# A change to a kernel

A Trainium2 kernel in Tile for eight cores. Each change is traced through the code before it is run; then its result is given, and at the end why.

## The inputs

From the reference program:

~~~python
kernel_name = 'mk_conv_seq_d1_conv_nhwc768_a1ea62'
~~~

The reference program's inputs, by name, type and shape, before any split over the cores:

~~~text
x: bfloat16 [1, 48, 48, 768]
L0_conv_qkv_w: bfloat16 [768, 2304]
L0_conv_qkv_b: bfloat16 [2304]
L0_conv_proj_w: bfloat16 [768, 768]
L0_conv_proj_b: bfloat16 [768]
L0_conv_rel_pos_h: bfloat16 [95, 64]
L0_conv_rel_pos_w: bfloat16 [95, 64]
L0_conv_ln1_g: bfloat16 [768]
L0_conv_ln1_b: bfloat16 [768]
L0_conv_ln2_g: bfloat16 [768]
L0_conv_ln2_b: bfloat16 [768]
L0_conv_mlp_w1: bfloat16 [768, 3072]
L0_conv_mlp_b1: bfloat16 [3072]
L0_conv_mlp_w2: bfloat16 [3072, 768]
L0_conv_mlp_b2: bfloat16 [768]
~~~

## The kernel

This version passes the check below.

~~~python
from contextlib import ExitStack
import numpy as np
import ml_dtypes
import concourse.bass as bass
from concourse import mybir
BF = mybir.dt.bfloat16
F32 = mybir.dt.float32
AF = mybir.ActivationFunctionType
ALU = mybir.AluOpType
AX = mybir.AxisListType
P = 128
TOK = 288
NH = 12
C = 768
HID = 3072
NB = 96
SAFE = 70.0
GROUPS = [list(range(8))]
def input_shard_spec():
    return {"x": (None, ("core_a", "core_b", "hbm"), None, None)}
def _onehot():
    o = np.zeros((64, 18, 8, 16), np.float32)
    for t in range(18):
        for r in range(8):
            h = 6 * r + t // 3
            o[47 - h, t, r, :] = 1.0
    for j in range(16):
        o[48 + 15 - j, :, :, j] = 1.0
    return o.reshape(64, 18 * 128).astype(ml_dtypes.bfloat16)
def kernel(tc, ins, outs):
    nc = tc.nc
    I = {k.replace("L0_conv_", ""): v[(slice(None),) * len(v.shape)] for k, v in ins.items()}
    out_d = outs[0][:, :, :, :].flatten().rearrange("(n c) -> n c", c=C)
    x_d = I["x"].flatten().rearrange("(a p c) -> p a c", a=3, p=NB)
    oneh_d = nc.inline_tensor(_onehot(), name="onehot_keys")
    iden_d = nc.inline_tensor(np.eye(128, dtype=ml_dtypes.bfloat16), name="identity_bf16")
    st = ExitStack()
    cst = st.enter_context(tc.sbuf_pool(name="cst", bufs=1))
    print("sbuf remaining", nc.sbuf_bytes_remaining)
    ident = cst.tile([P, P], BF, name="ident")
    vecT = cst.tile([P, 72], F32, name="vecT")
    vecU = cst.tile([P, 42], F32, name="vecU")
    negh = cst.tile([P, 1], F32, name="negh")
    projw = cst.tile([P, 6, C], BF, name="projw")
    w1 = cst.tile([P, 6, HID], BF, name="w1")
    xb = cst.tile([NB, 3, C], F32, name="xb")
    attnT = cst.tile([P, 6, TOK], BF, name="attnT")
    elp = st.enter_context(tc.sbuf_pool(name="elp", bufs=1))
    offs = [0]
    def early(shape, name, dt=BF):
        n = int(np.prod(shape[1:])) * mybir.dt.size(dt)
        n = (n + 31) // 32 * 32
        t = elp.tile(shape, dt, name=name, offset=offs[0])
        offs[0] += n
        return t
    wqkv = early([P, 3, 3, 6, 256], "wqkv")
    xnT = early([P, 6, TOK], "xnT")
    kst = early([P, 6, TOK], "kst")
    xoff = offs[0]
    xsb = early([NB, 3, C], "xsb")
    pbb = early([NB, C], "pbb")
    vecr = early([30, P], "vecr")
    vecs = early([42, P], "vecs")
    relr = early([P, 2, 64], "relr")
    w2 = elp.tile([P, 24, C], BF, name="w2", offset=0)
    qh = elp.tile([P, 3, TOK], BF, name="qh", offset=36864)
    vh = elp.tile([P, 18, 65], BF, name="vh", offset=36864 + 1728)
    ats = ExitStack()
    atp = ats.enter_context(tc.sbuf_pool(name="atp", bufs=1))
    relT = atp.tile([64, 2, P], BF, name="relT")
    qaug = atp.tile([P, NH, 3, TOK], BF, name="qaug")
    kaugs = atp.tile([P, 2, 18, P], BF, name="kaugs")
    kaug = [kaugs[:, i] for i in range(2)]
    kgs = atp.tile([P, 6, 8, TOK], BF, name="kgs")
    vst = [atp.tile([NB, 3, 260], BF, name=f"vst{i}") for i in range(3)]
    vgs = atp.tile([P, 3, 18, 260], BF, name="vgs")
    attn = atp.tile([P, 3, C], BF, name="attn")
    wk = ats.enter_context(tc.sbuf_pool(name="wkA", bufs=2))
    nc.vector.memset(w1[:, 0, 0:512], 0.0)
    for a in (0, 1, 2):
        (nc.scalar if a == 1 else nc.sync).dma_start(out=xsb[:, a, :], in_=x_d[:, a, :])
    nc.scalar.preload_act_table(AF.Exp)
    nc.sync.dma_start(out=ident[:], in_=iden_d[:, :])
    wq_d = I["qkv_w"].rearrange("(k p) n -> p k n", p=P)
    def load_w(g, s):
        return nc.sync.dma_start(out=wqkv[:, g, s], in_=wq_d[:, :, s * C + g * 256:s * C + g * 256 + 256])
    load_w(0, 1)
    pid = nc.gpsimd.partition_id()
    rows = [("ln1_g", 18, 6), ("ln1_b", 24, 6), ("qkv_b", 0, 18), ("ln2_g", 30, 6), ("ln2_b", 36, 6),
            ("mlp_b2", 42, 6), ("mlp_b1", 48, 24)]
    for n, r0, k in rows[:3]:
        nc.scalar.dma_start(out=vecr[r0:r0 + k, :], in_=I[n].rearrange("(r c) -> r c", c=P))
    nc.gpsimd.memset(relr[:], 0.0)
    nc.gpsimd.memset(negh[:], -0.5)
    nc.gpsimd.dma_start(out=relr[0:53, 0, :], in_=I["rel_pos_h"][bass.ds(pid * 6, 53), :])
    nc.gpsimd.dma_start(out=relr[0:95, 1, :], in_=I["rel_pos_w"][:, :])
    load_w(0, 0)
    load_w(0, 2)
    for i in range(2):
        nc.sync.dma_start(out=kaug[i][64:128], in_=oneh_d[:, :].rearrange("p (t c) -> p t c", c=P))
    nc.sync.dma_start(out=pbb[:], in_=I["proj_b"].partition_broadcast(NB))
    for w_ in (1, 0, 2):
        load_w(1, w_)
    for n, r0, k in rows[3:]:
        nc.sync.dma_start(out=vecs[r0 - 30:r0 - 30 + k, :], in_=I[n].rearrange("(r c) -> r c", c=P))
    def after(dma, ins_):
        tc.add_manual_dep(dma.ins, ins_.ins.name, mybir.DependencyInfo(mybir.DependencyClass.Sync, mybir.DependencyReason.DATA),
                          reason="load later")
    EN = mybir.EngineType
    ms = ExitStack()
    ms.enter_context(tc.manual_schedule(engines={EN.PE, EN.DVE, EN.Activation}))
    ps = ExitStack()
    psS = ps.enter_context(tc.psum_pool(name="psS", bufs=2))
    psV = ps.enter_context(tc.psum_pool(name="psV", bufs=2))
    psM = ps.enter_context(tc.psum_pool(name="psM", bufs=2))
    qn = [0]
    def bank(dt=F32):
        qn[0] += 1
        cols = 512 if dt == F32 else 1024
        if qn[0] % 2:
            return psM.tile([P, cols], dt, name="mm", tag="mm")
        return psV.tile([P, cols], dt, name="pv", tag="pv")
    wide = [True]
    def mmtile(dt=F32, cols=512):
        if wide[0]:
            return bank(dt)
        return psM.tile([P, cols], dt, name="mm", tag="mm")
    def layernorm_stats(src):
        stt = wk.tile([NB, 2, 6], F32, name="stt", tag="stt", bufs=3)
        mv = wk.tile([NB, 2], F32, name="mv", tag="mv", bufs=3)
        rstd = wk.tile([NB, 1], F32, name="rstd", tag="rstd", bufs=3)
        for i in range(2):
            nc.vector.bn_stats(stt[:, i, :], src[:, i * 384:(i + 1) * 384])
        nc.vector.bn_aggr(mv[:], stt[:].rearrange("p a b -> p (a b)"))
        nc.vector.tensor_scalar(mv[:, 1:2], mv[:, 1:2], 1e-5, None, ALU.add)
        nc.gpsimd.tensor_tensor(rstd[:], mv[:, 1:2], negh[0:NB], ALU.pow)
        return mv, rstd
    def layernorm_apply(src, st_, y=None):
        if y is None:
            y = wk.tile([NB, C], BF, name="lny", tag="lny", bufs=3)
        nc.vector.tensor_scalar(y[:], src, st_[0][:, 0:1], st_[1][:], ALU.subtract, ALU.mult)
        return y
    def warm(n, cols=512):
        pw = psM.tile([P, 512], F32, name="mm", tag="mm")
        for _ in range(n):
            nc.tensor.matmul(pw[:, 0:cols], w1[:, 0, 0:P], w1[:, 0, 0:cols], start=True, stop=True)
    warm(17)
    xp = [psS.tile([P, 1024], F32, name="s", tag="s") for _ in range(2)]
    xpb = [t[:].bitcast(BF) for t in xp]
    def xslot(m):
        return xpb[m // 3][:, (m % 3) * TOK:(m % 3 + 1) * TOK]
    junk = projw[0:NB, 3, :]
    sm = wk.tile([NB, 4], F32, name="sm")
    mv2 = wk.tile([NB, 2], F32, name="mv", tag="mv", bufs=3)
    rs2 = wk.tile([NB, 1], F32, name="rstd", tag="rstd", bufs=3)
    nc.scalar.activation(junk, xsb[:, 2, :], AF.Identity, accum_out=sm[:, 0:1])
    nc.scalar.activation(junk, xsb[:, 2, :], AF.Square, accum_out=sm[:, 1:2])
    lns = [layernorm_stats(xsb[:, a, :]) for a in range(2)]
    ys = [layernorm_apply(xsb[:, 0, :], lns[0], projw[0:NB, 0, :])]
    nc.vector.tensor_scalar(mv2[:, 0:1], sm[:, 0:1], 1.0 / C, None, ALU.mult)
    nc.vector.tensor_scalar(sm[:, 2:3], sm[:, 1:2], 1.0 / C, 1e-5, ALU.mult, ALU.add)
    nc.vector.scalar_tensor_tensor(sm[:, 3:4], mv2[:, 0:1], mv2[:, 0:1], sm[:, 2:3], ALU.mult, ALU.subtract)
    nc.vector.tensor_scalar(mv2[:, 1:2], sm[:, 3:4], -1.0, 1e-5, ALU.mult, ALU.max)
    nc.gpsimd.tensor_tensor(rs2[:], mv2[:, 1:2], negh[0:NB], ALU.pow)
    lns.append((mv2, rs2))
    ys += [layernorm_apply(xsb[:, a, :], lns[a], projw[0:NB, a, :]) for a in (1, 2)]
    for a in range(3):
        for m in range(6):
            nc.tensor.transpose(xslot(m)[:, a * NB:(a + 1) * NB], ys[a][:, m * P:(m + 1) * P], ident[0:NB, 0:NB])
        if a == 1:
            pt0 = mmtile(BF, 1024)
            nc.tensor.transpose(pt0[:, 0:30], vecr[:], ident[0:30, 0:30])
            nc.vector.tensor_copy(vecT[:, 0:30], pt0[:, 0:30])
    pt = mmtile(BF, 1024)
    for i in range(2):
        nc.tensor.transpose(pt[0:64, i * P:(i + 1) * P], relr[:, i, :], ident[:])
    for m in (0, 3, 1, 4, 2, 5):
        if m < 3:
            nc.vector.tensor_scalar(xnT[:, m, :], xslot(m), vecT[:, 18 + m:19 + m], vecT[:, 24 + m:25 + m], ALU.mult, ALU.add)
        else:
            nc.scalar.activation(xnT[:, m, :], xslot(m), AF.Identity, bias=vecT[:, 24 + m:25 + m], scale=vecT[:, 18 + m:19 + m])
    nc.scalar.copy(relT[:].rearrange("p a b -> p (a b)"), pt[0:64, 0:256])
    for g in range(3):
        nc.gpsimd.memset(vst[g][:].rearrange("p a (h c) -> p a h c", c=65)[:, :, :, 64:65], 1.0)
    zsel = wk.tile([P, 106], BF, name="zsel", bufs=1)
    sst = wk.tile([P, 4], F32, name="sst", bufs=1)
    kall = wk.tile([P, 8], F32, name="kall", bufs=1)
    flag = wk.tile([1, 1], mybir.dt.int32, name="flag", bufs=1)
    sstb = wk.tile([P, 4], BF, name="sstb", bufs=1)
    smx = wk.tile([4, 1], BF, name="smx", bufs=1)
    mx = wk.tile([1, 4], F32, name="mx", bufs=1)
    ones = wk.tile([1, P], BF, name="ones", bufs=1)
    rjunk = wk.tile([P, 64], BF, name="rjunk", bufs=1)
    half = wk.tile([P, 4], F32, name="half", bufs=1)
    nc.gpsimd.memset(zsel[:], 0.0)
    nc.gpsimd.memset(zsel[0:64, 42:43], 1.0)
    nc.gpsimd.memset(zsel[64:128, 43:44], 1.0)
    nc.gpsimd.memset(sst[:], 0.0)
    nc.gpsimd.memset(ones[:], 1.0)
    nc.gpsimd.memset(half[:], 0.5)
    sq = wqkv[:, 0].rearrange("p a b c -> p (a b c)")[:, 0:12 * TOK].rearrange("p (s m t) -> p s m t", s=2, t=TOK)
    def squares(g):
        for e in range(2):
            q2 = qaug[0:64, 4 * g + e:4 * g + e + 3:2, 0, :]
            nc.vector.tensor_tensor(sq[64 * e:64 * e + 64, 0, 2 * g:2 * g + 2, :], q2, q2, ALU.mult)
        k2 = kst[:, 2 * g:2 * g + 2, :]
        nc.vector.tensor_tensor(sq[:, 1, 2 * g:2 * g + 2, :], k2, k2, ALU.mult)
    def norms():
        pn = mmtile()
        for s_ in range(2):
            for j in range(6):
                o = 42 - (32 * s_ + 2 * j)
                nc.tensor.matmul(pn[0:64, 0:TOK], zsel[:, o:o + 64], sq[:, s_, j, :], start=s_ + j == 0, stop=s_ + j == 6)
        nc.vector.tensor_reduce(sst[0:32, 0:1], pn[0:32, 0:TOK], AX.X, ALU.max)
        nc.vector.tensor_reduce(sst[32:64, 1:2], pn[32:64, 0:TOK], AX.X, ALU.max)
        for i_ in range(2):
            nc.scalar.activation(rjunk[:], relr[:, i_, :], AF.Square, accum_out=sst[:, 2 + i_:3 + i_])
        kx = wk.tile([P, 1], F32, name="kx", bufs=1)
        nc.gpsimd.tensor_copy(kx[:], sst[:, 1:2])
        n = cc.remote_dma_broadcast_einops(kall[:], kx[:], remote_sem=cc.sems[7], repeat="R p f -> S p (R f)")
        cc.wait_inc(cc.sems[7], n, acquire=[kall[:]])
    def norm_max1():
        nc.vector.tensor_reduce(sst[:, 1:2], kall[:], AX.X, ALU.max)
        nc.vector.tensor_copy(sstb[:], sst[:])
    def norm_max2():
        pt = mmtile(BF, 1024)
        nc.tensor.transpose(pt[0:4, 0:P], sstb[:], ident[:])
        nc.vector.tensor_reduce(smx[:], pt[0:4, 0:P], AX.X, ALU.max)
    def norm_max3():
        pt = mmtile(BF, 1024)
        nc.tensor.transpose(pt[0:1, 0:4], smx[:], ident[0:4, 0:4])
        nc.vector.tensor_copy(mx[:], pt[0:1, 0:4])
        nc.gpsimd.tensor_tensor(mx[:], mx[:], half[0:1], ALU.pow)
        nc.gpsimd.tensor_tensor(mx[:, 1:2], mx[:, 1:2], mx[:, 2:3], ALU.add)
        nc.gpsimd.tensor_tensor(mx[:, 1:2], mx[:, 1:2], mx[:, 3:4], ALU.add)
        nc.gpsimd.tensor_tensor(mx[:, 0:1], mx[:, 0:1], mx[:, 1:2], ALU.mult)
        nc.gpsimd.tensor_scalar(flag[:], mx[:, 0:1], SAFE, None, ALU.is_gt)
    cs = ExitStack()
    cc = cs.enter_context(tc.collective(replica_groups=GROUPS, sems=8,
                                        shared_outs=[kgs[:, p] for p in range(6)] + [vgs[:, g] for g in range(3)] + [kall[:]]))
    sK = {0: cc.sems[0], 1: cc.sems[1], 2: cc.sems[2], 3: cc.sems[2], 4: cc.sems[3], 5: cc.sems[3]}
    sV = [cc.sems[4], cc.sems[5], cc.sems[6]]
    def k_pair(p):
        g, o = p // 2, (p % 2) * P
        pk = mmtile()
        for k in range(6):
            nc.tensor.matmul(pk[:, 0:TOK], wqkv[:, g, 1, k, o:o + P], xnT[:, k, :], start=k == 0, stop=k == 5)
        nc.vector.tensor_scalar(kst[:, p, :], pk[:, 0:TOK], vecT[:, 6 + p:7 + p], 0.125, ALU.add, ALU.mult)
        return cc.remote_dma_broadcast_einops(kgs[:, p], kst[:, p, :], remote_sem=sK[p], repeat="R p f -> S p R f")
    def q_pair(p):
        g, o = p // 2, (p % 2) * P
        pq = mmtile()
        for k in (0, 3, 1, 4, 2, 5):
            nc.tensor.matmul(pq[:, 0:TOK], wqkv[:, g, 0, k, o:o + P], xnT[:, k, :], start=k == 0, stop=k == 5)
        for e in range(2):
            src = pq[64 * e:64 * e + 64, 0:TOK]
            b = vecT[64 * e:64 * e + 64, p:p + 1]
            if p == 1:
                nc.scalar.activation(qaug[0:64, 2 * p + e, 0, :], src, AF.Identity, bias=b)
            else:
                nc.vector.tensor_scalar(qaug[0:64, 2 * p + e, 0, :], src, b, None, ALU.add)
    def rel_pieces(h0):
        nh = 4
        qv = qaug[0:64, h0:h0 + nh, 0, :]
        if h0 < 8:
            rst = w1[0:48, 1 + h0 // 4, 0:nh * TOK].rearrange("p (h t) -> p h t", h=nh)
        else:
            rst = elp.tile([48, nh, TOK], BF, name="rst", offset=xoff)[:]
        out = []
        def height(r0):
            pr = mmtile()
            for r in range(r0, r0 + 2):
                o = (r - r0) * nh * 48
                nc.tensor.matmul(pr[64:112, o:o + nh * 48], relT[:, 0, r:r + 48], qv[:, :, r * 48:(r + 1) * 48], start=True, stop=True)
            dst = qaug[64:112, h0:h0 + nh, 0, r0 * 48:(r0 + 2) * 48].rearrange("p h (r w) -> p h r w", w=48)
            src = pr[64:112, 0:384].rearrange("p (r h w) -> p h r w", h=nh, w=48)
            (nc.scalar.copy if h0 == 0 and r0 != 2 else nc.vector.tensor_copy)(dst, src)
        def width(w0):
            pr = mmtile()
            for w in range(w0, w0 + 16):
                o = (w - w0) * nh * 6
                nc.tensor.matmul(pr[0:48, o:o + nh * 6], relT[:, 1, w:w + 48], qv[:, :, w::48], start=True, stop=True)
            dst = rst.rearrange("p h (r w) -> p h r w", w=48)[:, :, :, w0:w0 + 16]
            src = pr[0:48, 0:384].rearrange("p (w h r) -> p h r w", h=nh, r=6)
            (nc.scalar.copy if h0 == 0 and w0 == 16 else nc.vector.tensor_copy)(dst, src)
            if w0 == 32:
                for u in range(3):
                    nc.sync.dma_start(out=qaug[112:128, h0:h0 + nh, u, :], in_=rst[32 - 16 * u:48 - 16 * u])
        def versions():
            for h in range(h0, h0 + nh):
                nc.vector.tensor_copy(qaug[0:112, h, 1:3, :], qaug[0:112, h, 0:1, :].to_broadcast([112, 2, TOK]))
        for w0 in (0, 16, 32):
            out.append(lambda w0=w0: width(w0))
        for r0 in (0, 2):
            out.append(lambda r0=r0: height(r0))
        out.append(lambda: (height(4), versions()))
        return out
    vlast = [None] * 3
    def v_piece(g, a):
        pv = mmtile()
        for k in range(6):
            nc.tensor.matmul(pv[0:NB, 0:256], xnT[:, k, a * NB:(a + 1) * NB], wqkv[:, g, 2, k, :], start=k == 0, stop=k == 5)
        vlast[g] = (nc.scalar.copy if g == 0 else nc.vector.tensor_copy)(vst[g][:, a, :].rearrange("p (h c) -> p h c", c=65)[:, :, 0:64],
                                         pv[0:NB, 0:256].rearrange("p (h c) -> p h c", c=64))
    def v_send(g):
        n = 0
        for a in range(3):
            n += cc.remote_dma_broadcast_einops(vgs[:, g, a * 6:(a + 1) * 6, :], vst[g][:, a, :], remote_sem=sV[g],
                                                repeat="R (t j) c -> S (R j) t c", sizes=dict(t=6, j=16))
        cc.wait_inc(sV[g], n, acquire=[vgs[:, g]])
    def kwait(ps_, incs):
        cc.wait_inc(sK[ps_[0]], sum(incs), acquire=[kgs[:, p] for p in ps_])
    def reorder(h):
        ka = kaug[h % 2]
        src = kgs[64 * (h % 2):64 * (h % 2) + 64, h // 2].rearrange("p R (t j) -> p t R j", j=16)
        for i in range(3):
            nc.vector.tensor_copy(ka[0:64, 6 * i:6 * i + 6, :].rearrange("p t (R j) -> p t R j", j=16), src[:, 6 * i:6 * i + 6])
    pvs, ptiles, stiles = {}, {}, {}
    def score(i):
        h, r = divmod(i, 6)
        ka = kaug[h % 2]
        s = stiles[i] = psS.tile([P, 1024], F32, name="s", tag="s")
        for u in range(3):
            for hf in range(2):
                i6 = 2 * u + hf
                o = (i6 // 3) * 512 + (i6 % 3) * 144
                nc.tensor.matmul(s[:, o:o + 144], ka[:, 3 * r + u, :], qaug[:, h, u, hf * 144:hf * 144 + 144], start=True, stop=True)
    def expo(i):
        s = stiles.pop(i)
        p = ptiles[i] = wk.tile([P, 3, TOK], BF, name="p", tag="p", bufs=4)
        return nc.scalar.activation(p[:].rearrange("p a b -> p (a b)").rearrange("p (b c) -> p b c", b=2),
                                    s[:].rearrange("p (b c) -> p b c", b=2)[:, :, 0:432], AF.Exp)
    def pvmm(i):
        h, r = divmod(i, 6)
        if r == 0:
            pvs[h] = psV.tile([P, 512], F32, name="pv", tag="pv")
        pv, p = pvs[h], ptiles.pop(i)
        hg, ho = h // 4, (h % 4) * 65
        for u in range(3):
            for n, q0 in enumerate((0, 128, 160)):
                nc.tensor.matmul(pv[:, n * 65:n * 65 + 65], p[:, u, q0:q0 + 128], vgs[:, hg, 3 * r + u, ho:ho + 65],
                                 start=(r == 0 and u == 0 and n == 0), stop=(r == 5 and u == 2 and n == 2), skip_group_check=True)
        if r == 5:
            pv3 = pv[:, 0:195].rearrange("p (i c) -> p i c", c=65)
            rc = wk.tile([P, 3, 1], F32, name="rc", tag="rc")
            nc.vector.reciprocal(rc[:], pv3[:, :, 64:65])
            nc.vector.tensor_tensor(attn[:, :, h * 64:h * 64 + 64], pv3[:, :, 0:64], rc[:].to_broadcast([P, 3, 64]), ALU.mult)
    def attn_tr(m, pvb=False):
        pt = mmtile(BF, 1024) if m < 5 and not pvb else psV.tile([P, 1024], BF, name="pv", tag="pv")
        for i in range(2):
            nc.tensor.transpose(pt[:, i * P:(i + 1) * P], attn[:, i, m * P:(m + 1) * P], ident[:])
        nc.tensor.transpose(pt[:, 256:288], attn[96:128, 2, m * P:(m + 1) * P], ident[96:128, 96:128])
        nc.vector.tensor_scalar(attnT[:, m, :], pt[:, 0:TOK], vecT[:, 12 + m:13 + m], None, ALU.add)
    pps = {}
    def proj_mm(a, ks):
        if a not in pps:
            if a == 0:
                pps[a] = [psM.tile([P, 512], F32, name="mm", tag="mm") for _ in range(2)]
            else:
                t = psS.tile([P, 1024], F32, name="s", tag="s")
                pps[a] = [t[:, 0:512], t[:, 512:1024]]
        for k in ks:
            for n in range(2):
                nc.tensor.matmul(pps[a][n][0:NB, 0:384], attnT[:, k, a * NB:(a + 1) * NB], projw[:, k, n * 384:(n + 1) * 384],
                                 start=k == 0, stop=k == 5, skip_group_check=a == 0)
    def exact_attention():
        macc = wk.tile([P, 3, TOK], F32, name="macc", bufs=1)
        nm = wk.tile([1, 2, TOK], BF, name="nm", bufs=1)
        oacc = wk.tile([P, 3, 65], F32, name="oacc", bufs=1)
        mf = macc[:].rearrange("p a b -> p (a b)").rearrange("p (b c) -> p b c", b=2)
        def scores(e, r, shift):
            s_ = psS.tile([P, 1024], F32, name="s", tag="s")
            for i6 in range(6):
                u, hf = divmod(i6, 2)
                o = (i6 // 3) * 512 + (i6 % 3) * 144
                nc.tensor.matmul(s_[:, o:o + 144], kaugs[:].rearrange("p e t c -> p (e t c)")[:, bass.ds(e * 2304 + r * 384 + u * 128, 128)],
                                 qh[:, u, hf * 144:hf * 144 + 144],
                                 start=i6 % 3 == 0, stop=not shift and i6 % 3 == 2, skip_group_check=True)
            for i6 in range(6 if shift else 0):
                hf = i6 % 2
                o = (i6 // 3) * 512 + (i6 % 3) * 144
                for part in range(2):
                    nc.tensor.matmul(s_[:, o:o + 144], ones[:], nm[:, part, hf * 144:hf * 144 + 144],
                                     start=False, stop=part == 1 and i6 % 3 == 2, skip_group_check=True)
            return s_[:].rearrange("p (b c) -> p b c", b=2)[:, :, 0:432]
        def head(g, pp, e):
            pr = g * 2 + pp
            nc.vector.tensor_copy(qh[:].rearrange("p a b -> p (a b)"),
                                  qaug[:].rearrange("p h a b -> p (h a b)")[:, bass.ds(pr * (6 * TOK) + e * 3 * TOK, 3 * TOK)])
            nc.vector.tensor_copy(vh[:].rearrange("p (o t) c -> p o t c", o=1), vgs[:, bass.ds(g, 1), :, bass.ds(pp * 130 + e * 65, 65)])
            nc.vector.memset(macc[:], -3.0e38)
            nc.vector.memset(oacc[:], 0.0)
            with tc.For_i(0, 6) as r:
                nc.vector.tensor_tensor(mf, mf, scores(e, r, False), ALU.max)
            nc.vector.tensor_tensor(macc[:, 0, :], macc[:, 0, :], macc[:, 1, :], ALU.max)
            nc.vector.tensor_tensor(macc[:, 0, :], macc[:, 0, :], macc[:, 2, :], ALU.max)
            nc.gpsimd.partition_all_reduce(macc[:, 1, :], macc[:, 0, :], P, bass.bass_isa.ReduceOp.max)
            nc.vector.tensor_scalar(nm[:, 0, :], macc[0:1, 1, :], -1.0, None, ALU.mult)
            nc.vector.tensor_tensor(macc[0:1, 2, :], macc[0:1, 1, :], nm[:, 0, :], ALU.add)
            nc.vector.tensor_scalar(nm[:, 1, :], macc[0:1, 2, :], -1.0, None, ALU.mult)
            with tc.For_i(0, 6) as r:
                s3 = scores(e, r, True)
                p = wk.tile([P, 3, TOK], BF, name="p", tag="p", bufs=4)
                nc.scalar.activation(p[:].rearrange("p a b -> p (a b)").rearrange("p (b c) -> p b c", b=2), s3, AF.Exp)
                pv = psV.tile([P, 512], F32, name="pv", tag="pv")
                for u in range(3):
                    for n, q0 in enumerate((0, 128, 160)):
                        nc.tensor.matmul(pv[:, n * 65:n * 65 + 65], p[:, u, q0:q0 + 128],
                                         vh[:].rearrange("p t c -> p (t c)")[:, bass.ds(r * 195 + u * 65, 65)],
                                         start=u + n == 0, stop=u == 2 and n == 2, skip_group_check=True)
                nc.vector.tensor_tensor(oacc[:], oacc[:], pv[:, 0:195].rearrange("p (i c) -> p i c", c=65), ALU.add)
            rc = wk.tile([P, 3, 1], F32, name="rc", tag="rc")
            nc.vector.reciprocal(rc[:], oacc[:, :, 64:65])
            for i_ in range(3):
                nc.vector.tensor_scalar(attn[:, i_, bass.ds(pr * 128 + e * 64, 64)], oacc[:, i_, 0:64], rc[:, i_, :], None, ALU.mult)
        with tc.For_i(0, 3) as g:
            with tc.For_i(0, 2) as pp:
                for e in range(2):
                    nc.vector.tensor_copy(kaugs[0:64, e].rearrange("p t (R j) -> p t R j", j=16),
                                          kgs[64 * e:64 * e + 64, bass.ds(g * 2 + pp, 1)].rearrange("p o R (t j) -> p (o t) R j", j=16))
                with tc.For_i(0, 2) as e:
                    head(g, pp, e)
    kincs = {}
    def k_last(p):
        kincs[p] = k_pair(p)
        if p < 2:
            kwait([p], [kincs[p]])
        elif p % 2 == 1:
            kwait([p - 1, p], [kincs[p - 1], kincs[p]])
    def group_work(g):
        ks_ = [lambda p=p: k_last(p) for p in (2 * g, 2 * g + 1)]
        qs_ = [lambda p=p: q_pair(p) for p in (2 * g, 2 * g + 1)]
        r = rel_pieces(4 * g)
        v = [lambda a=a: v_piece(g, a) for a in range(2)] + [lambda: (v_piece(g, 2), v_send(g))]
        if g == 0:
            return qs_ + ks_[0:1] + r + [lambda: reorder(0)] + v
        return ks_ + qs_ + r + v + [lambda: squares(g)]
    for f in group_work(0):
        f()
    for s in (1, 0, 2):
        after(load_w(2, s), vlast[0])
    ptv = mmtile(BF, 1024)
    nc.tensor.transpose(ptv[:, 0:42], vecs[:], ident[0:42, 0:42])
    nc.vector.tensor_copy(vecU[:], ptv[:, 0:42])
    for a in range(3):
        nc.gpsimd.tensor_tensor(xb[:, a, :], xsb[:, a, :], pbb[:], ALU.add)
    wide[0] = False
    fill = [lambda: k_last(1)] + group_work(1)
    score(0)
    score(1)
    for i in range(72):
        e = expo(i)
        if i == 18:
            after(nc.sync.dma_start(out=projw[:], in_=I["proj_w"].rearrange("(k p) n -> p k n", p=P)), e)
        if 21 <= i < 39 and i % 3 == 0:
            k = i // 3 - 7
            after(nc.sync.dma_start(out=w1[:, k, :], in_=I["mlp_w1"][k * P:(k + 1) * P, :]), e)
        if i == 18:
            assert not fill
            fill = group_work(2) + [lambda: squares(0), norms]
        if i > 1 and fill and (i < 18 or i % 2 == 0):
            fill.pop(0)()
        if i in (56, 58, 60):
            (norm_max1, norm_max2, norm_max3)[i // 2 - 28]()
        if i == 67:
            unsafe = nc.values_load(flag[0:1, 0:1], min_val=0, max_val=1)
        if i % 12 == 1 and i > 1:
            attn_tr(i // 12 - 1)
        if i % 6 == 0 and i < 66:
            reorder(i // 6 + 1)
        if i + 2 < 72:
            score(i + 2)
        if i in (63, 65, 67, 69, 71):
            proj_mm(0, [(i - 63) // 2])
        pvmm(i)
    assert not fill
    w2_d = I["mlp_w2"]
    for k in range(6):
        nc.sync.dma_start(out=w2[:, 4 * k:4 * k + 4, :], in_=w2_d[k * 512:(k + 1) * 512, :].rearrange("(a p) n -> p a n", p=P))
    cs.close()
    with tc.If(unsafe > 0):
        exact_attention()
        for m in range(5):
            attn_tr(m, True)
        proj_mm(0, range(5))
    proj_mm(1, range(2))
    attn_tr(5)
    proj_mm(1, range(2, 4))
    ats.close()
    tl = st.enter_context(tc.sbuf_pool(name="tl", bufs=1, reuse_waits="tile"))
    wk = st.enter_context(tc.sbuf_pool(name="wkB", bufs=2, reuse_waits="tile"))
    x1 = tl.tile([NB, 3, C], F32, name="x1")
    xn2T = tl.tile([P, 6, 3, NB], BF, name="xn2T")
    hT = tl.tile([P, 24, 3, NB], BF, name="hT")
    yst = tl.tile([NB, 3, C], BF, name="yst")
    og = [tl.tile([NB, 8, C], BF, name="og0"), None, None]
    og[1] = tl.tile([NB, 8, C], BF, name="og1")
    og[2] = tl.tile([NB, 8, C], BF, name="og2")
    fs = ExitStack()
    fc = fs.enter_context(tc.collective(replica_groups=GROUPS, sems=8, shared_outs=[o[:] for o in og]))
    def resid(a):
        for n in range(2):
            c = slice(n * 384, (n + 1) * 384)
            nc.vector.tensor_tensor(x1[:, a, c], pps[a][n][0:NB, 0:384], xb[:, a, c], ALU.add)
    def ln2_tr(a, y):
        pts = [bank(BF) for _ in range(2)]
        for m in range(6):
            nc.tensor.transpose(pts[m // 3][:, (m % 3) * NB:(m % 3 + 1) * NB], y[:, m * P:(m + 1) * P], ident[0:NB, 0:NB])
        for m in (0, 3, 1, 4, 2, 5):
            s = pts[m // 3][:, (m % 3) * NB:(m % 3 + 1) * NB]
            if m < 3 or a > 0:
                nc.vector.tensor_scalar(xn2T[:, m, a, :], s, vecU[:, m:m + 1], vecU[:, 6 + m:7 + m], ALU.mult, ALU.add)
            else:
                nc.scalar.activation(xn2T[:, m, a, :], s, AF.Identity, bias=vecU[:, 6 + m:7 + m], scale=vecU[:, m:m + 1])
    def mlp1(a, bs=range(24)):
        for b in bs:
            pm = bank()
            for k in range(6):
                nc.tensor.matmul(pm[:, 0:NB], w1[:, k, b * P:(b + 1) * P], xn2T[:, k, a, :], start=k == 0, stop=k == 5)
            nc.scalar.activation(hT[:, b, a, :], pm[:, 0:NB], AF.Gelu, bias=vecU[:, 18 + b:19 + b])
    def mlp2_mm(a, m):
        pm = bank()
        for k in range(24):
            nc.tensor.matmul(pm[:, 0:NB], w2[:, k, m * P:(m + 1) * P], hT[:, k, a, :], start=k == 0, stop=k == 23)
        yT = wk.tile([P, NB], BF, name="yT", tag="yT")
        nc.vector.tensor_scalar(yT[:], pm[:, 0:NB], vecU[:, 12 + m:13 + m], None, ALU.add)
        return yT
    def mlp2_tr(a, m, yT):
        pt = bank(BF)
        nc.tensor.transpose(pt[0:NB, 0:P], yT[:], ident[:])
        nc.vector.tensor_tensor(yst[:, a, m * P:(m + 1) * P], pt[0:NB, 0:P], x1[:, a, m * P:(m + 1) * P], ALU.add)
    out_v = out_d.rearrange("(R a p) c -> a p R c", a=3, p=NB)
    def send(a, c0, c1, sem):
        n = fc.remote_dma_broadcast_einops(og[a][:, :, c0:c1], yst[:, a, c0:c1], remote_sem=fc.sems[sem], repeat="R p f -> S p R f")
        fc.wait_inc(fc.sems[sem], n, acquire=[og[a][:, :, c0:c1]])
        nc.sync.dma_start(out=out_v[a][:, :, c0:c1], in_=og[a][:, :, c0:c1])
    def mlp2(a):
        prev = None
        for m in range(7):
            yT = mlp2_mm(a, m) if m < 6 else None
            if m > 0:
                mlp2_tr(a, m - 1, prev)
            if a == 0 and m == 6:
                send(a, 0, C, 0)
            elif a == 1 and m in (2, 4, 6):
                send(a, (m - 2) * P, m * P, m // 2)
            elif a == 2 and m in (2, 4, 5, 6):
                c0 = {2: 0, 4: 2, 5: 4, 6: 5}[m]
                send(a, c0 * P, m * P, {2: 4, 4: 5, 5: 6, 6: 7}[m])
            prev = yT
    proj_mm(0, [5])
    resid(0)
    l0 = layernorm_stats(x1[:, 0, :])
    y0 = layernorm_apply(x1[:, 0, :], l0)
    proj_mm(1, [4, 5])
    proj_mm(2, range(6))
    nc.scalar.preload_act_table(AF.Gelu)
    ln2_tr(0, y0)
    resid(1)
    l1 = layernorm_stats(x1[:, 1, :])
    y1 = layernorm_apply(x1[:, 1, :], l1)
    mlp1(0, range(0, 15))
    ln2_tr(1, y1)
    resid(2)
    l2 = layernorm_stats(x1[:, 2, :])
    y2 = layernorm_apply(x1[:, 2, :], l2)
    mlp1(0, range(15, 24))
    mlp1(1, range(0, 12))
    ln2_tr(2, y2)
    mlp1(1, range(12, 24))
    mlp2(0)
    mlp1(2)
    mlp2(1)
    mlp2(2)
    fs.close()
    ms.close()
    ps.close()
    st.close()
~~~

## The check

Each version is built for the chip and then run in the instruction-level simulator with its race detector on. The run must end, and the outputs must be finite and agree with the reference within bounds. A version can fail by a data race, a semaphore race, a deadlock, NaN or inf, wrong values, a read of memory that it has not written, or a refusal by the build. The simulator fills memory that was never written with NaN and refuses most reads of bytes that still belong to an earlier tile. Tile gives a tile its slot at its first write; tiles of one tag take their slots in the order in which the code first writes them, while other ready work may be reordered; a deadlock over slots is found when the kernel is built.

## Change 1, to the kernel above

~~~diff
--- before.py
+++ after.py
@@ -74,7 +74,9 @@
     kgs = atp.tile([P, 6, 8, TOK], BF, name="kgs")
     vst = [atp.tile([NB, 3, 260], BF, name=f"vst{i}") for i in range(3)]
     vgs = atp.tile([P, 3, 18, 260], BF, name="vgs")
-    attn = atp.tile([P, 3, C], BF, name="attn")
+    attn = atp.tile([P, 2, C], BF, name="attn")
+    attn3 = atp.tile([P, C], BF, name="attn3")
+    pleft = atp.tile([P, 18, 4, 32], BF, name="pleft")
     wk = ats.enter_context(tc.sbuf_pool(name="wkA", bufs=2))
     nc.vector.memset(w1[:, 0, 0:512], 0.0)
     for a in (0, 1, 2):
@@ -336,21 +338,41 @@
             pvs[h] = psV.tile([P, 512], F32, name="pv", tag="pv")
         pv, p = pvs[h], ptiles.pop(i)
         hg, ho = h // 4, (h % 4) * 65
+        nc.vector.tensor_copy(pleft[:, 3 * r:3 * r + 3, h % 4, :], p[:, :, 256:288])
         for u in range(3):
-            for n, q0 in enumerate((0, 128, 160)):
-                nc.tensor.matmul(pv[:, n * 65:n * 65 + 65], p[:, u, q0:q0 + 128], vgs[:, hg, 3 * r + u, ho:ho + 65],
-                                 start=(r == 0 and u == 0 and n == 0), stop=(r == 5 and u == 2 and n == 2), skip_group_check=True)
+            for n in range(2):
+                nc.tensor.matmul(pv[:, n * 65:n * 65 + 65], p[:, u, n * 128:n * 128 + 128], vgs[:, hg, 3 * r + u, ho:ho + 65],
+                                 start=(r == 0 and u == 0 and n == 0), stop=(r == 5 and u == 2 and n == 1), skip_group_check=True)
         if r == 5:
-            pv3 = pv[:, 0:195].rearrange("p (i c) -> p i c", c=65)
-            rc = wk.tile([P, 3, 1], F32, name="rc", tag="rc")
+            pv3 = pv[:, 0:130].rearrange("p (i c) -> p i c", c=65)
+            rc = wk.tile([P, 2, 1], F32, name="rc", tag="rc")
             nc.vector.reciprocal(rc[:], pv3[:, :, 64:65])
-            nc.vector.tensor_tensor(attn[:, :, h * 64:h * 64 + 64], pv3[:, :, 0:64], rc[:].to_broadcast([P, 3, 64]), ALU.mult)
-    def attn_tr(m, pvb=False):
-        pt = mmtile(BF, 1024) if m < 5 and not pvb else psV.tile([P, 1024], BF, name="pv", tag="pv")
+            nc.vector.tensor_tensor(attn[:, :, h * 64:h * 64 + 64], pv3[:, :, 0:64], rc[:].to_broadcast([P, 2, 64]), ALU.mult)
+    attnl = {}
+    def left_mm(g):
+        pl = mmtile() if g < 2 else psV.tile([P, 512], F32, name="pv", tag="pv")
+        for t in range(18):
+            for c in range(4):
+                nc.tensor.matmul(pl[32 * c:32 * c + 32, 0:65], pleft[:, t, c, :], vgs[:, g, t, c * 65:c * 65 + 65],
+                                 start=t == 0, stop=t == 17, skip_group_check=True)
+        rl = wk.tile([P, 1], F32, name="rl", tag="rl")
+        al = attnl[g] = wk.tile([P, 2, 64], BF, name="al", tag="al")
+        nc.vector.reciprocal(rl[:], pl[:, 64:65])
+        for e in range(2):
+            nc.vector.tensor_scalar(al[:, e, :], pl[:, 0:64], rl[:], None, ALU.mult)
+    def left_tr(g):
+        pt = mmtile(BF, 1024) if g < 2 else psV.tile([P, 1024], BF, name="pv", tag="pv")
+        nc.tensor.transpose(pt[:, 0:P], attnl.pop(g)[:].rearrange("p a b -> p (a b)"), ident[:])
+        for m in (2 * g, 2 * g + 1):
+            for e in range(2):
+                q = slice(64 * e, 64 * e + 64)
+                o = 32 * (2 * (m - 2 * g) + e)
+                nc.vector.tensor_scalar(attnT[q, m, 256:288], pt[q, o:o + 32], vecT[q, 12 + m:13 + m], None, ALU.add)
+    def attn_tr(m):
+        pt = mmtile(BF, 1024) if m < 5 else psV.tile([P, 1024], BF, name="pv", tag="pv")
         for i in range(2):
             nc.tensor.transpose(pt[:, i * P:(i + 1) * P], attn[:, i, m * P:(m + 1) * P], ident[:])
-        nc.tensor.transpose(pt[:, 256:288], attn[96:128, 2, m * P:(m + 1) * P], ident[96:128, 96:128])
-        nc.vector.tensor_scalar(attnT[:, m, :], pt[:, 0:TOK], vecT[:, 12 + m:13 + m], None, ALU.add)
+        nc.vector.tensor_scalar(attnT[:, m, 0:256], pt[:, 0:256], vecT[:, 12 + m:13 + m], None, ALU.add)
     pps = {}
     def proj_mm(a, ks):
         if a not in pps:
@@ -362,14 +384,15 @@
         for k in ks:
             for n in range(2):
                 nc.tensor.matmul(pps[a][n][0:NB, 0:384], attnT[:, k, a * NB:(a + 1) * NB], projw[:, k, n * 384:(n + 1) * 384],
-                                 start=k == 0, stop=k == 5, skip_group_check=a == 0)
+                                 start=k == 0, stop=k == 5, skip_group_check=a < 2)
     def exact_attention():
-        macc = wk.tile([P, 3, TOK], F32, name="macc", bufs=1)
-        nm = wk.tile([1, 2, TOK], BF, name="nm", bufs=1)
+        flat = pleft[:].rearrange("p t c q -> p (t c q)")
+        macc = flat[:, 0:6 * TOK].bitcast(F32).rearrange("p (a b) -> p a b", a=3)
+        nm = flat[0:1, 6 * TOK:8 * TOK].rearrange("p (a b) -> p a b", a=2)
         oacc = wk.tile([P, 3, 65], F32, name="oacc", bufs=1)
-        mf = macc[:].rearrange("p a b -> p (a b)").rearrange("p (b c) -> p b c", b=2)
+        mf = flat[:, 0:6 * TOK].bitcast(F32).rearrange("p (b c) -> p b c", b=2)
+        s_ = psS.tile([P, 1024], F32, name="s", tag="s")
         def scores(e, r, shift):
-            s_ = psS.tile([P, 1024], F32, name="s", tag="s")
             for i6 in range(6):
                 u, hf = divmod(i6, 2)
                 o = (i6 // 3) * 512 + (i6 % 3) * 144
@@ -388,7 +411,7 @@
             nc.vector.tensor_copy(qh[:].rearrange("p a b -> p (a b)"),
                                   qaug[:].rearrange("p h a b -> p (h a b)")[:, bass.ds(pr * (6 * TOK) + e * 3 * TOK, 3 * TOK)])
             nc.vector.tensor_copy(vh[:].rearrange("p (o t) c -> p o t c", o=1), vgs[:, bass.ds(g, 1), :, bass.ds(pp * 130 + e * 65, 65)])
-            nc.vector.memset(macc[:], -3.0e38)
+            nc.vector.memset(macc, -3.0e38)
             nc.vector.memset(oacc[:], 0.0)
             with tc.For_i(0, 6) as r:
                 nc.vector.tensor_tensor(mf, mf, scores(e, r, False), ALU.max)
@@ -412,7 +435,8 @@
             rc = wk.tile([P, 3, 1], F32, name="rc", tag="rc")
             nc.vector.reciprocal(rc[:], oacc[:, :, 64:65])
             for i_ in range(3):
-                nc.vector.tensor_scalar(attn[:, i_, bass.ds(pr * 128 + e * 64, 64)], oacc[:, i_, 0:64], rc[:, i_, :], None, ALU.mult)
+                dst = attn[:, i_, bass.ds(pr * 128 + e * 64, 64)] if i_ < 2 else attn3[:, bass.ds(pr * 128 + e * 64, 64)]
+                nc.vector.tensor_scalar(dst, oacc[:, i_, 0:64], rc[:, i_, :], None, ALU.mult)
         with tc.For_i(0, 3) as g:
             with tc.For_i(0, 2) as pp:
                 for e in range(2):
@@ -420,6 +444,14 @@
                                           kgs[64 * e:64 * e + 64, bass.ds(g * 2 + pp, 1)].rearrange("p o R (t j) -> p (o t) R j", j=16))
                 with tc.For_i(0, 2) as e:
                     head(g, pp, e)
+        with tc.For_i(0, 6) as m:
+            pt = psV.tile([P, 1024], BF, name="pv", tag="pv")
+            for i in range(2):
+                nc.tensor.transpose(pt[:, i * P:(i + 1) * P], attn[:, i, bass.ds(m * P, P)], ident[:])
+            nc.tensor.transpose(pt[:, 256:384], attn3[:, bass.ds(m * P, P)], ident[:])
+            aT = attnT[:].rearrange("p m t -> p (m t)")
+            nc.vector.tensor_scalar(aT[:, bass.ds(m * TOK, 256)], pt[:, 0:256], vecT[:, bass.ds(m + 12, 1)], None, ALU.add)
+            nc.vector.tensor_scalar(aT[:, bass.ds(m * TOK + 256, 32)], pt[:, 352:384], vecT[:, bass.ds(m + 12, 1)], None, ALU.add)
     kincs = {}
     def k_last(p):
         kincs[p] = k_pair(p)
@@ -466,6 +498,10 @@
             unsafe = nc.values_load(flag[0:1, 0:1], min_val=0, max_val=1)
         if i % 12 == 1 and i > 1:
             attn_tr(i // 12 - 1)
+        if i in (24, 48):
+            left_mm(i // 24 - 1)
+        if i in (25, 49):
+            left_tr(i // 24 - 1)
         if i % 6 == 0 and i < 66:
             reorder(i // 6 + 1)
         if i + 2 < 72:
@@ -478,14 +514,14 @@
     for k in range(6):
         nc.sync.dma_start(out=w2[:, 4 * k:4 * k + 4, :], in_=w2_d[k * 512:(k + 1) * 512, :].rearrange("(a p) n -> p a n", p=P))
     cs.close()
+    left_mm(2)
+    proj_mm(1, range(2))
+    attn_tr(5)
+    left_tr(2)
     with tc.If(unsafe > 0):
         exact_attention()
-        for m in range(5):
-            attn_tr(m, True)
         proj_mm(0, range(5))
-    proj_mm(1, range(2))
-    attn_tr(5)
-    proj_mm(1, range(2, 4))
+        proj_mm(1, range(2))
     ats.close()
     tl = st.enter_context(tc.sbuf_pool(name="tl", bufs=1, reuse_waits="tile"))
     wk = st.enter_context(tc.sbuf_pool(name="wkB", bufs=2, reuse_waits="tile"))
@@ -552,7 +588,7 @@
     resid(0)
     l0 = layernorm_stats(x1[:, 0, :])
     y0 = layernorm_apply(x1[:, 0, :], l0)
-    proj_mm(1, [4, 5])
+    proj_mm(1, range(2, 6))
     proj_mm(2, range(6))
     nc.scalar.preload_act_table(AF.Gelu)
     ln2_tr(0, y0)
~~~

### Trace

1. The diff, in order.
 - Tiles: `attn` becomes `[P, 2, C]`; `attn3` `[P, C]` and `pleft` `[P, 18, 4, 32]` BF are new in `atp`.
 - `pvmm`: copies columns 256:288 of `p` into `pleft`; two matmuls per `u` instead of three; 130 PSUM columns.
 - `left_mm` and `left_tr`: new; PSUM tags `mm` or `pv`, work tags `rl`, `al`, third-block columns of `attnT`.
 - `attn_tr`: only columns 0:256.
 - `proj_mm`: group check skipped for `a < 2`.
 - `exact_attention`: `macc`, `nm` become views of `pleft`; one `s_` for all loops; `dst` split; a transposing loop over `m`.
 - Main loop: `left_mm` at 24 and 48, `left_tr` at 25 and 49.
 - Tail: `left_mm(2)`, `proj_mm(1, range(2))`, `attn_tr(5)`, `left_tr(2)` before the `If`; a repeat of `proj_mm(1, range(2))` in it; then `range(2, 6)`.

2. Space, in bytes per partition. `cst`: 256+288+192+32+9216+36864+9216+3456 = 59520. `elp`: the last early tile ends at 41472; `w2`, `qh`, `vh` and `rst` end below it. `atp`: 512+20736+9216+27648+4704+28096, plus `attn` 3072, `attn3` 1536, `pleft` 4608 = 100128. `wkA`: 8288 for the old tags without `macc`, `nm`, `oacc`; plus 800 for `oacc`, 512 for `al`, 64 for `rl` = 9664. The total is 210784. The Trainium skill's SBUF page gives about 208 KiB usable, so about 2000 bytes remain. The old total was 210208; the removed `macc` (3456) and `nm` (1152) pay for `pleft` exactly, and growth is 576.

3. Is `pleft` full before `left_mm(0)`? `pvmm(i)` writes `pleft[:, 3 * r:3 * r + 3, h % 4, :]` with shape [128, 3, 32], matching `p[:, :, 256:288]`. For i = 0 that is t 0..2, c 0; for i = 23, h=3, r=5: t 15..17, c 3. All 72 (t, c) blocks are written by i = 23. At i = 24 `left_mm(0)` stands before `pvmm(24)`, the first overwrite, so the reads take group 0 and Tile makes the copy wait for them. At 48 the same holds for group 1; group 2 is complete after i = 71, and `left_mm(2)` follows the loop.

4. Can four open accumulation groups share one bank in `left_mm`? Outputs are `pl[32 * c:32 * c + 32, 0:65]`, with `start=t == 0` for each c. The Trainium skill's PSUM page makes the zero region the bank times the quadrants written, and calls groups in different quadrants of one bank independent. Each c is one quadrant, so a start at c=1 does not clear c=0. They are column tiles using the same K=128 rows; that page lets different column tiles access one bank together. Start partitions 0, 32, 64, 96 are legal. All 128 rows of columns 0:65 get written, so `pl[:, 64:65]` is defined for the reciprocal.

5. Does `left_tr` place the heads correctly? Row 32c+q of `pl` is token 256+q of head 4g+c. `al` holds the 64 values twice, so the transpose has row 64e+d, column 32c+q. For m=2g+1, e=1: o = 32*3, c=3, head 4g+3 = 2m+1, stored in rows 64:128 of `attnT[:, m, 256:288]`. For m=2g, e=0, c=0. The bias and all operands use the same partitions `q`. The BF transpose writes a BF tile, unit step and even length. It closes.

6. `pvmm` itself: the first matmul clears the bank; n=1 has no start and finds clear bits, so it overwrites columns 65:130; later ones add. `rc` is `[P, 2, 1]`, its broadcast `[P, 2, 64]`, and `attn[:, :, ...]` has the same shape. Columns 130:195 are no longer read.

7. Could slots deadlock? `wide[0]` is false, so `left_mm(0)`, `left_tr(0)`, `left_mm(1)` and `left_tr(1)` take tag `mm`, two slots. At 24, 25, 48 and 49 every other `mm` tile is evacuated by lines already written, and `pps[0]` takes both slots only at i = 63. `left_mm(2)`, `attn_tr(5)` and `left_tr(2)` use `pv`, and `pvs[11]` is read out at i = 71. On DVE the `pleft` copy waits for `expo(i)`, which needs `score(i)`, written two iterations earlier. `rl` waits for PE work that needs only copies through i-1. Program order satisfies each wait; no cycle forms.

8. Tag `s`: `proj_mm(1, range(2))` now holds one `psS` slot across the `If`. That is why per-call score tiles became one `s_`: one slot for `pps[1]`, one for `s_`. `proj_mm(2, ...)` follows `s_`'s last use and takes that slot. `s_` is first written inside a nested loop, while its `tile()` call is outside; `oacc` has that same pattern with a first write inside the head loop. In the second loop the matmuls restart per bank at `i6 % 3 == 0`, so reuse gives fresh sums.

9. Is `proj_mm(1, range(2))` early? It reads `attnT[:, 0:2, 96:192]`, written by `attn_tr(0)` and `attn_tr(1)` at i = 13 and 25. If the branch is taken, the repeat has `start=k == 0` and overwrites. Afterwards `range(2, 6)` adds k = 2..5, `attn_tr(5)` having filled k=5. `proj_mm(2, ...)` reads tokens 192:288, complete from `attn_tr` and `left_tr`.

10. Views in the exact path: `flat[:, 0:1728]` bitcast to F32 is 864 = 3*288 elements; `nm` is columns 1728:2304, 576 = 2*288, disjoint. Group 2's `pleft` readers precede the branch, in `left_mm(2)`, and both views belong to the tile, so dependencies are tracked. `memset(macc, -3.0e38)` precedes the first read; `nm` is written before the shifted scores.

11. The loop over `m`: `attn3` is written for all 12 heads before its read; rows 96:128 of block three are tokens 256:288, matching `pt[:, 352:384]`. Dynamic PE operands already occur with `kaugs` and `vh`. The one new form is `vecT[:, bass.ds(m + 12, 1)]`, a pointer scalar at a register offset. The Trainium skill does not say whether that form is refused; no printed line shows a refusal.

12. No fault follows from the printed lines. The riskiest new access is the reuse of `pleft` across groups, closed by `left_mm` standing before `pvmm(i)` at 24 and 48. Remaining doubts are the register-offset scalar, the margin of about 2000 bytes and `s_` across sibling loops. The forecast is that the version passes.

Verdict before the run: it passes the check (chance of passing: 77 in 100).

### Result

The version passed the check.

## Why change 1 passed

A near version deadlocked:

~~~text
concourse.bass_interp.DeadlockException: Deadlock detected!
Tile s_2357 (needed by I-2303, BassTileLoopBlock from kernel.py::440) is waiting for a slot of tag 's' (without tag= or offset=, a tile's tag is its name) of pool 'psS' (bufs=2); only 1 of that tag's slots is held (by s_2286), but this control-flow block can't start until as many are free as its body uses.
If the tiles on a line above must be live at the same time, raise bufs= for their tag or give some of them another tag.
Core 0 deadlocked waiting for tile slot s_2357 (space=PSUM, bytes=524288, tag=Some("s_psS_167")) in instruction I-2303
[cut]
~~~

From that version to this one:

~~~diff
--- before.py
+++ after.py
@@ -392,6 +392,6 @@
         oacc = wk.tile([P, 3, 65], F32, name="oacc", bufs=1)
         mf = flat[:, 0:6 * TOK].bitcast(F32).rearrange("p (b c) -> p b c", b=2)
+        s_ = psS.tile([P, 1024], F32, name="s", tag="s")
         def scores(e, r, shift):
-            s_ = psS.tile([P, 1024], F32, name="s", tag="s")
             for i6 in range(6):
                 u, hf = divmod(i6, 2)
~~~

The easiest break was PSUM tag `s`, `bufs=2`. The change moves `proj_mm(1, range(2))` ahead of `with tc.If(unsafe > 0):`, and its accumulator `pps[1]` takes one `s` slot there and keeps it until `resid(1)`, after the join. One slot is left for the exact path.

In this version `s_ = psS.tile([P, 1024], F32, name="s", tag="s")` stands once in `exact_attention()`, before `def scores`, so both `For_i(0, 6)` loops use the same tile and the body needs one slot. Sharing is sound: each pass restarts both banks with `start=i6 % 3 == 0`, and Tile orders the matmuls after the reader of the previous pass.

In the near version the same line sits inside `scores`, which is called in two loops and so makes two tiles. The message says a `BassTileLoopBlock` cannot start until as many slots are free as its body uses, while only one is held, by `s_2286`; that is `pps[1]`, the only `s` tile written before the block and still used after it. The body therefore wanted more than the one free slot: its two calls of `scores` make two tiles. The rule comes from the message: a control-flow block needs as many slots free at entry as its body uses where, as here, it uses no tile of the tag written before it. Here two tiles counted as two slots although their uses follow one another. The count is of slots, not of tiles without limit: the `If` of the kernel before the change makes six `pv` tiles with `bufs=2`, and that kernel passes. Before the change nothing held `s` at the `If`, since `proj_mm(1, range(2))` came after it.

On a chip. No chip run of this version is shown, and a pass in the simulator leaves that open.

The trace in hindsight. The forecast was right. Step 8 decided it: it counts one slot for `pps[1]`, one for `s_`, and names that as the reason for the single tile. It did not state the entry rule, which the message supplies.

Step 2 holds on a recount. With each tile padded to 32 bytes, `p` takes 6912, the tags `stt`, `mv`, `rstd`, `sm` and `rc` take 512, and the tiles with `bufs=1` from `zsel` to `half`, with `kx`, take 864, which gives 8288. Every call of `layernorm_apply` under `wkA` passes `y`, so `lny` takes nothing there. The run does not print the total.

The result settles step 11's doubt about `vecT[:, bass.ds(m + 12, 1)]` and step 2's margin for the build.

To carry over. When an accumulator is opened before a Tile control-flow block, is not used in it and stays live past it, count the slots of its tag that remain against the slots the block's body uses. Tiles made by a helper called in several loops count separately, up to the tag's `bufs`.
